# A change to a kernel

A Trainium2 kernel in raw Bass. Each change is traced through the code before it is run; then its result is given, and at the end why.

## The inputs

From the reference program:

~~~python
kernel_name = 'mk_macaron_d1_jaxref_r4_582f08'
_drawn_inputs = setup_inputs
def setup_inputs(seed: int=0):
    np.random.seed(seed)
    _w = jnp.asarray
    def _L0_attn_setup():
        import jax, jax.numpy as jnp
        import numpy as np
        B, S, HID = (2, 512, 256)
        H, DH = (16, 64)
        RAMP = 32
        NEG = -1000000000.0
        def _split_heads(x):
            b, s, _ = x.shape
            return x.reshape(b, s, H, DH).transpose(0, 2, 1, 3)
        key = jax.random.key(seed)
        ks = jax.random.split(key, 6)
        sc = 1.0 / np.sqrt(HID)
        return {'query': jax.random.normal(ks[0], (B, S, HID), dtype=jnp.float32), 'Wq': jax.random.normal(ks[1], (HID, H * DH), dtype=jnp.float32) * sc, 'Wk': jax.random.normal(ks[2], (HID, H * DH), dtype=jnp.float32) * sc, 'Wv': jax.random.normal(ks[3], (HID, H * DH), dtype=jnp.float32) * sc, 'Wo': jax.random.normal(ks[4], (H * DH, HID), dtype=jnp.float32) * sc, 'span_val': jax.random.uniform(ks[5], (1, H, 1, 1), dtype=jnp.float32, minval=0.0, maxval=0.2)}
    _L0_attn_in = _L0_attn_setup()
    def _L0_ffn_setup():
        import jax, jax.numpy as jnp
        import numpy as np
        BLOCK = 16
        _GRID = jnp.array([0.0, 0.5, 1.0, 1.5, 2.0, 3.0, 4.0, 6.0], dtype=jnp.float32)
        _MID = jnp.array([0.25, 0.75, 1.25, 1.75, 2.5, 3.5, 5.0], dtype=jnp.float32)
        def fp4_quant_dequant(x):
            shape = x.shape
            xb = x.reshape(shape[:-1] + (shape[-1] // BLOCK, BLOCK))
            scale = jnp.max(jnp.abs(xb), axis=-1, keepdims=True) / 6.0
            scale = jnp.maximum(scale, jnp.float32(1e-12))
            xn = xb / scale
            idx = jnp.searchsorted(_MID, jnp.abs(xn))
            q = _GRID[idx] * jnp.sign(xn) * scale
            return q.reshape(shape)
        def fp4_linear(x, w):
            xq = fp4_quant_dequant(x)
            wq = fp4_quant_dequant(w)
            return jnp.einsum('bsk,nk->bsn', xq, wq)
        key = jax.random.key(seed)
        k1, k2, k3, k4 = jax.random.split(key, 4)
        H, I = (256, 704)
        x = jax.random.normal(k1, (4, 1024, H), dtype=jnp.float32)
        w_gate = jax.random.normal(k2, (I, H), dtype=jnp.float32) * 0.02
        w_up = jax.random.normal(k3, (I, H), dtype=jnp.float32) * 0.02
        w_down = jax.random.normal(k4, (H, I), dtype=jnp.float32) * 0.02
        return {'x': x, 'w_gate': w_gate, 'w_up': w_up, 'w_down': w_down}
    _L0_ffn_in = _L0_ffn_setup()
    _d = {'L0_attn_query': _L0_attn_in['query'], 'L0_attn_Wq': _L0_attn_in['Wq'], 'L0_attn_Wk': _L0_attn_in['Wk'], 'L0_attn_Wv': _L0_attn_in['Wv'], 'L0_attn_Wo': _L0_attn_in['Wo'], 'L0_attn_span_val': _L0_attn_in['span_val'], 'L0_ffn_w_gate': _L0_ffn_in['w_gate'], 'L0_ffn_w_up': _L0_ffn_in['w_up'], 'L0_ffn_w_down': _L0_ffn_in['w_down']}
    _x0 = _d['L0_attn_query']
    _d['L0_attn_query'] = jax.random.normal(jax.random.fold_in(jax.random.key(seed), 1), (8, 1024, 256), dtype=_x0.dtype)
    del _x0
    return _d
def setup_inputs(seed=0):
    import zlib
    import numpy as np
    out = dict(_drawn_inputs(seed))
    spreads = {}
    factors = {'L0_attn_span_val': 24.762}
    for name, (base, spread) in spreads.items():
        noise = np.random.default_rng([zlib.crc32(name.encode()), seed]).standard_normal(out[name].shape)
        drawn = base * np.exp(spread * noise) if base else spread * noise
        out[name] = jnp.asarray(drawn.astype(out[name].dtype))
    for name, factor in factors.items():
        out[name] = (out[name] * factor).astype(out[name].dtype)
    return out
~~~

## The kernel

This version passes the check below. Parts that the changes do not touch are left out, as marked.

~~~python
from contextlib import ExitStack
import concourse.bass as bass
from concourse import mybir
F32 = mybir.dt.float32
F32R = mybir.dt.float32r
BF16 = mybir.dt.bfloat16
F16 = mybir.dt.float16
I32 = mybir.dt.int32
ALU = mybir.AluOpType
ACT = mybir.ActivationFunctionType
AX = mybir.AxisListType
P = 128
BATCH, SEQ, HID = 8, 1024, 256
HEADS, DH = 16, 64
INNER = 704
TOKENS = BATCH * SEQ
QB = 16
# ... lines 18 to 20 left out
HALF_I = INNER // 2
XB, HB = HID // QB, INNER // QB
MACROS = TOKENS // (2 * P)
UNROLL = 4
# ... lines 25 to 32 left out
QT = SEQ // P
# ... lines 34 to 49 left out
def ffn_weights(nc, ctx, args, wgt):
    sb = lambda name, shape, dt=F32: ctx.enter_context(nc.sbuf_tensor("prep_" + name, shape, dt))
    sem = Sems(nc, ctx, "prep")
# ... lines 53 to 56 left out
    amax, scale, tied, recip = (sb(n, [P, wide // QB]) for n in ("amax", "scale", "tied", "recip"))
    ident = sb("ident", [P, P])
    ps = ctx.enter_context(nc.psum_tensor("prep_ps", [P, 4, 1024], F32))
# ... lines 60 to 117 left out
    def on_tensor(pe):
        pe.wait_ge(sem("ident"), 1)
        for i, (g, k) in enumerate(groups):
# ... lines 121 to 123 left out
            for t in range(IT):
                at = t * HID + k * P if g < 2 else k * IPAD + t * P
                last = nc.tensor.transpose(ps[:, i % 4, t * P:(t + 1) * P], wq[g][:, at:at + P], ident[:])
            last.then_inc(sem("turned"), 1)
# ... lines 128 to 131 left out
            act.wait_ge(sem("turned"), i + 1)
# ... lines 133 to 136 left out
WIDE = 2 * INNER + 2 * HID
XCOL = 2 * INNER
NB = WIDE // QB
def ffn_pass(nc, tag, src, dst, dram, wgt, reload):
    with ExitStack() as ctx:
        sb = lambda name, shape, dt=F32: ctx.enter_context(nc.sbuf_tensor(f"{tag}_{name}", shape, dt))
        sem = Sems(nc, ctx, tag)
# ... lines 144 to 152 left out
        unit = sb("unit", [P, WIDE])
# ... lines 154 to 157 left out
        scale = sb("scale", [P, 2, NB])
# ... lines 159 to 165 left out
        gu_ps = ctx.enter_context(nc.psum_tensor(f"{tag}_gu_ps", [P, 4, 512], F32))
        xT_ps = ctx.enter_context(nc.psum_tensor(f"{tag}_xT_ps", [P, 512], F32))
        hT_ps = ctx.enter_context(nc.psum_tensor(f"{tag}_hT_ps", [P, 1024], F32))
        down_ps = ctx.enter_context(nc.psum_tensor(f"{tag}_down_ps", [P, 512], F32))
# ... lines 170 to 173 left out
        rows = lambda dram_ap, m: dram_ap.rearrange("(m p j) k -> m p (j k)", p=P, j=2)[m]
# ... lines 175 to 191 left out
        def _(sp):
# ... lines 193 to 209 left out
            def body(i, k, r):
# ... lines 211 to 213 left out
                done = i - 2 * UNROLL + 1
# ... lines 215 to 225 left out
        def _(dve):
# ... lines 227 to 241 left out
                    dve.wait_ge(sem("unit"), m)
# ... lines 243 to 249 left out
                    dve.wait_ge(sem("unit"), m + AHEAD_X)
# ... lines 251 to 266 left out
                nc.vector.tensor_scalar(scale[:, par, blk], amax[:, blk], SIXTH, MIN_SCALE, ALU.mult, ALU.max).then_inc(sem("scale"), 1)
# ... lines 268 to 271 left out
                                        ALU.mult).then_inc(sem("unit"), 1)
# ... lines 273 to 284 left out
            def residual(m, k, turn):
                dve.wait_ge(sem("down_done"), 2 * m + 2)
                dve.wait_ge(sem(f"res_loaded{k}"), turn * 16 + 16)
                if has(m - UNROLL):
                    dve.wait_ge(sem(f"stored{k}"), turn * 16)
                nc.vector.scalar_tensor_tensor(out=x_out[:, k, :], in0=down_ps[:], scalar=0.5, in1=x_res[:, k, :],
                                               op0=ALU.mult, op1=ALU.add).then_inc(sem("residual_done"), 1)
# ... lines 292 to 310 left out
        def _(pool):
# ... lines 312 to 319 left out
            def scale_rows(m, par):
                pool.wait_ge(sem("code"), m + 1)
                pool.wait_ge(sem("scale"), m + 1)
                if has(m - 1):
                    pool.wait_ge(sem("x_turned"), m)
                nc.gpsimd.tensor_tensor(blocks_of(x_q[:]), blocks_of(code[:, XCOL:]), per_block(scale[:, par, XCOL // QB:], 2 * XB),
                                        ALU.mult).then_inc(sem("x_q"), 1)
            def scale_inner(m, j, par):
                pool.wait_ge(sem("code"), m + AHEAD_X + 1)
                pool.wait_ge(sem("scale"), m + AHEAD_X + 1)
                if has(m - 2):
                    pool.wait_ge(sem("h_turned"), 2 * m + j - 3)
                nc.gpsimd.tensor_tensor(blocks_of(h_q[:, par, j, :INNER]), blocks_of(code[:, j * INNER:(j + 1) * INNER]),
                                        per_block(scale[:, par, j * HB:(j + 1) * HB], HB), ALU.mult).then_inc(sem("h_q"), 1)
# ... lines 334 to 343 left out
        def _(act):
            act.wait_ge(sem("ident"), 1)
            nc.scalar.activation(minus[:], ident[:], ACT.Copy, scale=-1.0).then_inc(sem("minus"), 1)
            def coarsen(i):
                a, b = set_cols(i)
                act.wait_ge(sem("unit"), i + AHEAD_X + 1)
                nc.scalar.activation(coarse[:, a:b], unit[:, a:b], ACT.Abs, scale=2.0 ** 22).then_inc(sem("coarse"), 1)
            def out_rows(m, part, par):
# ... lines 352 to 354 left out
                nc.scalar.activation(xT[part][:, par].rearrange("p k n -> p (k n)"), xT_ps[:], ACT.Copy).then_inc(sem(("xT_hi", "xT_lo")[part]), 1)
            def out_inner(m, j, part):
# ... lines 357 to 360 left out
                nc.scalar.activation(hT[part][:, j].rearrange("p k n -> p (k n)"), hT_ps[:, :IPAD], ACT.Copy).then_inc(sem(("hT_hi", "hT_lo")[part]), 1)
# ... lines 362 to 386 left out
        def _(pe):
            def turn(out, data, first, last):
                return nc.tensor.matmul(out, data, ident[:], start=first, stop=last, is_transpose=True, skip_group_check=True)
            def turn_rows(m):
# ... lines 391 to 393 left out
                for n, (kt, j) in enumerate((kt, j) for kt in range(KT) for j in range(2)):
                    last = turn(xT_ps[:, n * P:(n + 1) * P], x_q[:, j * HID + kt * P:j * HID + (kt + 1) * P], n == 0, False)
                last.then_inc(sem("x_turned"), 1)
# ... lines 397 to 400 left out
            def turn_inner(m, j, par):
# ... lines 402 to 404 left out
                for kt in range(IT):
                    last = turn(hT_ps[:, kt * P:(kt + 1) * P], h_q[:, par, j, kt * P:(kt + 1) * P], kt % 4 == 0, False)
                last.then_inc(sem("h_turned"), 1)
            def rest_inner(m, j):
                pe.wait_ge(sem("hT_hi"), 2 * m + j + 1)
                for a, b in ((0, 4), (4, IT)):
                    last = nc.tensor.matmul(hT_ps[:, a * P:b * P], minus[:], hT[0][:, j, a:b].rearrange("p k n -> p (k n)"),
                                            start=False, stop=True, skip_group_check=True)
                last.then_inc(sem("h_rest"), 1)
            def product(m, j, par, half):
                passes = [(kt, a, b) for kt in range(KT) for a, b in ((0, 0), (0, 1), (1, 0))]
                for n, (kt, a, b) in enumerate(passes):
                    for c in (2 * half, 2 * half + 1):
                        last = nc.tensor.matmul(gu_ps[:, c, 0:HALF_I], xT[a][:, par, kt, j * P:(j + 1) * P],
                                                gu[b][:, kt, c * HALF_I:(c + 1) * HALF_I],
                                                start=n == 0, stop=n == len(passes) - 1)
                last.then_inc(sem(("gate_done", "up_done")[half]), 1)
# ... lines 422 to 431 left out
            def down_product(m, j):
# ... lines 433 to 436 left out
                for n, (kt, a, b) in enumerate(passes):
                    last = nc.tensor.matmul(down_ps[:, j * HID:(j + 1) * HID], hT[a][:, j, kt, :], down[b][:, kt, :],
                                            start=n == 0, stop=n == len(passes) - 1)
                last.then_inc(sem("down_done"), 1)
# ... lines 441 to 472 left out
SUM_EPS = 1e-8
PSCALE = 2.0 ** 14
VCOLS = 2 * (DH + 1)
VPART = (VCOLS, DH + 1)
CHUNK = 512
# ... lines 478 to 492 stand in the diff
        return [(0, 0, max(w, 2 * P))]
    first = CHUNK if w - CHUNK >= 2 * P else w - 2 * P
    return [(CHUNK - first, 0, first), (CHUNK, first, w - first)]
def starts_rows(b, r):
    return isinstance(r, int) and r == 0 and not (isinstance(b, int) and b == BATCH - 1)
def pair_steps(before, after, fresh, values, rows=False):
    q, k, v, turn_o, wo, turn_x = ([(kind, c, dg) for c in range(n)] for kind, n, dg in (
        ("q", 2, 1), ("k", 2, 1), ("v", 4, 1), ("o_turn", 2, -1), ("wo", 4, -1), ("x_turn", 4, 1)))
    pieces = q + k if after else [None] * 4
    if fresh:
        pieces = turn_x + q + k + v
    if not fresh:
        pieces += v[:2] if values and after else [None] * 2
# ... lines 506 to 563 stand in the diff
    sem = Sems(nc, ctx, "pa")
    names = ("wq", "wk", "wv", "wo")
    raw = [sb("raw_" + n, [P, 2048]) for n in names]
    parts = [[sb(f"{n}_{part}", [P, 2048], F32R) for part in ("hi", "lo")] for n in ("even", "odd")]
    big = sb("big", [P, 1])
    biggest = sb("biggest", [P, 1])
    expo = sb("expo", [P, 1])
    flip = sb("flip", [P, 1])
    unscale = sb("unscale", [P, 1])
    span = sb("span", [P, HEADS])
    index = sb("index", [P, QT], I32)
    place = sb("place", [P, QT])
    mask = sb("mask", [P, QT, HEADS])
    def load(sp):
        for i, n in enumerate(names):
# ... lines 579 to 581 left out
    def store(sp):
        for order, i in enumerate((2, 0, 1, 3)):
            sp.wait_ge(sem("lo"), order + 1)
# ... lines 585 to 604 left out
    def on_pool(pool):
        nc.gpsimd.iota(index[:], [[P, QT]], base=0, channel_multiplier=1).then_inc(sem("index"), 1)
        pool.wait_ge(sem("big"), 1)
        nc.gpsimd.partition_all_reduce(biggest[:], big[:], P, bass.bass_isa.ReduceOp.max).then_inc(sem("biggest"), 1)
        for order, i in enumerate((2, 0, 1, 3)):
# ... lines 610 to 612 left out
            hi, lo = parts[order % 2]
            nc.gpsimd.tensor_tensor(lo[:], raw[i][:], hi[:].bitcast(F32), ALU.subtract).then_inc(sem("lo"), 1)
    def on_scalar(act, first):
        for order, i in list(enumerate((2, 0, 1, 3)))[2 * first:2 * first + 2]:
# ... lines 617 to 623 left out
            nc.scalar.activation(parts[order % 2][0][:], raw[i][:], ACT.Copy).then_inc(sem("hi"), 1)
    def on_vector(dve):
# ... lines 626 to 633 left out
        dve.wait_ge(sem("index"), 1)
# ... lines 635 to 648 left out
        nc.vector.tensor_scalar(raw[3][:], raw[3][:], unscale[:, 0:1], None, ALU.mult).then_inc(sem("o_scaled"), 1)
        nc.vector.tensor_scalar(raw[2][:], raw[2][:], flip[:, 0:1], None, ALU.mult).then_inc(sem("v_scaled"), 1)
    return load, store, stored, on_pool, on_vector, on_scalar
def prepare(nc, args, dram, wgt, keep):
    with ExitStack() as ctx:
# ... lines 654 to 657 left out
        def _(sp):
# ... lines 659 to 663 left out
        def _(pool):
# ... lines 665 to 667 left out
        def _(dve):
            f_vector(dve, a_vector)
        @block.tensor
        def _(pe):
            f_tensor(pe)
        @block.scalar
        def _(act):
            f_scalar(act, a_scalar)
def attention(nc, src, dst, dram, keep):
    with ExitStack() as ctx:
        sb = lambda name, shape, dt=F32: ctx.enter_context(nc.sbuf_tensor("at_" + name, shape, dt))
        pb = lambda name, shape, dt=F32: ctx.enter_context(nc.psum_tensor("at_" + name, shape, dt))
        sem = Sems(nc, ctx, "at")
# ... lines 681 to 689 left out
        xT = [sb(f"xT_{part}", [P, KT, SEQ], F32R) for part in ("hi", "lo")]
        side = {n: [sb(f"{n}_{part}", [P, SEQ], F32R) for part in ("hi", "lo")] for n in "qk"}
        q_st, kh_st, kl_st = ([[sb(f"{n}{i}{a}", [P, SEQ], F32R) for a in range(2)] for i in range(2)] for n in ("q_st", "kh_st", "kl_st"))
        v_masked = sb("v_masked", [P, QT, 4, DH])
        twin_mask = sb("twin_mask", [P, QT, 4])
        v_cols = [sb(f"v_cols{i}", [P, QT, 2, VCOLS], F16) for i in range(2)]
        neg_max = sb("neg_max", [P, 4])
# ... lines 697 to 702 stand in the diff
        o_norm = sb("o_norm", [P, QT, 2, DH])
        oT = [sb(f"oT_{part}", [P, QT, P], F32R) for part in ("hi", "lo")]
        ident, ident_b, causal = sb("ident", [P, P]), sb("ident_b", [P, P], BF16), sb("causal", [P, P], BF16)
        s_ps = [pb(f"s_ps{i}", [P, 2 * CHUNK]) for i in range(2)]
        t_ps = [pb(f"t_ps{i}", [P, CHUNK]) for i in range(2)]
        o_ps = pb("o_ps", [P, CHUNK])
        side_ps = pb("side_ps", [P, CHUNK])
        start_ps = [side_ps, t_ps[0], t_ps[1], o_ps]
        block = ctx.enter_context(nc.Block())
        seq_rows = lambda ap, b: ap.rearrange("(b j p) k -> b p j k", b=BATCH, p=P)[b]
        def over_pairs(eng, start, pair, end):
            def sequence(b, first, last):
                pair(b, 0, 0, not first, True, False, 1)
# ... lines 716 to 718 left out
                pair(b, PAIRS - 1, 1, True, not last, not last, None)
# ... lines 720 to 726 left out
        def _(sp):
# ... lines 728 to 734 left out
            def place(g, par):
# ... lines 736 to 740 left out
                                         side[n][part][a * DH:(a + 1) * DH, :].bitcast(F32)).then_inc(sem(f"{n}_placed{par}"), 16)
            def start():
                load_x(0)
                load_qk(0, 0)
                load_v(0)
# ... lines 746 to 751 stand in the diff
                sp.dma_start(acc[:], seq_rows(src, b)).then_inc(sem("acc_loaded"), 16)
            def store_acc(b, count):
                sp.wait_ge(sem("wo_added"), count * (4 * PAIRS) + AHEAD["wo_added"])
# ... lines 755 to 760 stand in the diff
                if after:
# ... lines 762 to 767 stand in the diff
                sp.wait_ge(sem("wo_added"), g * 4 - 4 + AHEAD["wo_added"])
                sp.dma_start(w_out[par][:].rearrange("p s n -> p (s n)").bitcast(F32),
                             dram["wo"][r].rearrange("p s n -> p (s n)")).then_inc(sem(f"w_out{par}"), 16)
                if isinstance(r, int) and r == 0 and before:
                    store_acc(b - 1, b)
# ... lines 773 to 780 left out
        def _(pool):
# ... lines 782 to 791 left out
            pool.sem_inc(sem("v_cols"), AHEAD["v_cols"])
            def root(n):
                pool.wait_ge(sem("var_eps"), n)
                nc.gpsimd.tensor_tensor(rstd[:], var_eps[:], power[:], ALU.pow).then_inc(sem("rstd"), 1)
            def masks(g, r):
                if g is not None:
                    pool.wait_ge(sem("v_masked"), g * 2)
                    pool.sem_inc(sem("passed_pool"), 1)
# ... lines 800 to 806 stand in the diff
                for c in range(2):
                    pool.wait_ge(sem("v_masked"), 2 * g + (2 * c + 2 - 2 * par))
                    pool.sem_inc(sem("passed_pool"), 1)
                    rows = slice(c * (QT // 2), (c + 1) * (QT // 2))
                    vm = v_masked[:, rows, 2 * par:2 * par + 2, :]
                    nc.gpsimd.tensor_copy(vc[:, rows, :, 0:DH], vm).then_inc(sem("v_hi"), 1)
                    pool.wait_ge(sem("v_hi"), 2 * g + (c + 1))
                    nc.gpsimd.tensor_tensor(vc[:, rows, :, DH + 1:2 * DH + 1], vm, vc[:, rows, :, 0:DH], ALU.subtract).then_inc(sem("v_cols"), 1)
            def outputs(g):
                pool.wait_ge(sem("o_copied"), g * NU + (NU + AHEAD["o_copied"]))
                nc.gpsimd.tensor_tensor(o_sum[:], o_raw[:, :, :DH + 1], o_raw[:, :, DH + 1:], ALU.add).then_inc(sem("o_sum"), 1)
                pool.wait_ge(sem("rden"), g + 1)
                nc.gpsimd.tensor_tensor(o_norm[:].rearrange("p j a d -> p a j d"), o_sum[:, :, :DH].rearrange("p (a j) d -> p a j d", a=2),
                                        rden[:].rearrange("p (a j) -> p a j", a=2).unsqueeze(3).broadcast_to([P, 2, QT, DH]),
                                        ALU.mult).then_inc(sem("o_norm"), 1)
# ... lines 822 to 825 left out
            def pair(b, r, par, before, after, fresh, twin):
                g = b * PAIRS + r
                if after and par == 1:
                    masks(g + 1, 0 if fresh else r + 1)
                if before:
                    outputs(g - 1)
                if after:
# ... lines 833 to 835 left out
            pool.sem_inc(sem("o_sum"), AHEAD["o_sum"])
            over_pairs(pool, start, pair, lambda: outputs(BATCH * PAIRS - 1))
        @block.tensor
        def _(pe):
# ... lines 840 to 842 left out
            def project(w, c, g, par, bank):
                wts = w_qk[par]
                passes = [(kt, s, t) for kt in range(KT) for s, t in ((0, 0), (0, 1), (1, 0))]
                for i, (kt, s, t) in enumerate(passes):
                    last = nc.tensor.matmul(bank[:], wts[:, w, s, kt, :], xT[t][:, kt, c * CHUNK:(c + 1) * CHUNK],
                                            start=i == 0, stop=i == len(passes) - 1)
                last.then_inc(sem(("q_done", "k_done")[w]), 1)
            def project_values(c, g, bank):
# ... lines 851 to 853 left out
                for half in range(2):
                    tokens = slice((2 * c + half) * P, (2 * c + half + 1) * P)
                    for i, (kt, s, t) in enumerate(passes):
                        last = nc.tensor.matmul(bank[:, half * 2 * P:(half + 1) * 2 * P], xT[t][:, kt, tokens], w_v[:, s, kt, :],
                                                start=i == 0, stop=i == len(passes) - 1)
                last.then_inc(sem("v_done"), 1)
            def piece(kind, c, g, gp, par, par_p, prev, bank=side_ps):
# ... lines 861 to 869 left out
                if kind == "x_turn":
                    if c == 0:
                        pe.wait_ge(sem("xn"), g + QT)
                    for i in range(GROUP):
                        last = nc.tensor.transpose(bank[:, i * P:(i + 1) * P],
                                                   xn[:, (c % 2) * GROUP + i, (c // 2) * P:(c // 2 + 1) * P], ident[:])
                    last.then_inc(sem("x_turned"), 1)
                    return "xT_lo", gp + (c + 1)
                if kind == "o_turn":
                    if c == 0:
                        pe.wait_ge(sem("o_norm"), gp + 1)
                    for i in range(GROUP):
                        last = nc.tensor.transpose(side_ps[:, i * P:(i + 1) * P],
                                                   o_norm[:, c * GROUP + i].rearrange("p a d -> p (a d)"), ident[:])
                    last.then_inc(sem("o_turned"), 1)
# ... lines 885 to 888 left out
                for jj in range(2):
                    passes = ((0, 0), (0, 1), (1, 0))
                    for i, (s, t) in enumerate(passes):
                        last = nc.tensor.matmul(side_ps[:, jj * HID:(jj + 1) * HID], oT[s][:, 2 * c + jj, :], w_out[par_p][:, t, :],
                                                start=i == 0, stop=i == 2)
                last.then_inc(sem("wo_done"), 1)
# ... lines 895 to 897 left out
            def scores(n, g, par):
                a, j = UNITS[n]
# ... lines 900 to 902 left out
                pe.wait_ge(sem("exp_done"), g * NU + (n - 1 + AHEAD["exp_done"]))
                chunks = score_chunks(j)
                for ci, (col, k0, w) in enumerate(chunks):
# ... lines 906 to 908 left out
                    nc.tensor.matmul(out, qs, kh_st[par][a][:, k0:k0 + w], start=True, stop=False)
                    last = nc.tensor.matmul(out, qs, kl_st[par][a][:, k0:k0 + w], start=False, stop=not lastc)
                    if lastc:
                        diag = col + j * P - k0
                        last = nc.tensor.matmul(s_ps[n % 2][:, diag:diag + P], ident_b[:], causal[:], start=False, stop=True)
                last.then_inc(sem("scores_done"), 1)
            def turn(i, g):
                n, k0, count = GROUPS[i]
                if k0 == 0:
                    pe.wait_ge(sem("exp_done"), g * NU + (n + 1 + AHEAD["exp_done"]))
                pe.wait_ge(sem("eT_lo"), g * NG + (i - 1 + AHEAD["eT_lo"]))
                for b in range(count):
                    last = nc.tensor.transpose(t_ps[i % 2][:, b * P:(b + 1) * P], e_rows[:, n % 4, (k0 + b) * P:(k0 + b + 1) * P], ident[:])
                last.then_inc(sem("turned"), 1)
            def value(i, g, par):
                n, k0, count = GROUPS[i]
                a, j = UNITS[n]
                pe.wait_ge(sem("eT_lo"), g * NG + (i + 1 + AHEAD["eT_lo"]))
# ... lines 927 to 937 stand in the diff
                for n, (kind, c) in enumerate(START_PIECES):
                    if n == 4:
                        pe.wait_ge(sem("xT_lo"), 4)
                    out.append(piece(kind, c, 0, 0, 0, 1, out[n - 4] if n >= 4 else ("consts", 3), start_ps[n % 4]))
                scores(0, 0, 0)
                scores(1, 0, 0)
            def pair(b, r, par, before, after, fresh, twin):
                g = b * PAIRS + r
                pe.wait_ge(sem("wo_added"), g * 4 - 4 + AHEAD["wo_added"])
                pe.wait_ge(sem("v_masked"), g * 2 + (2 if par else 4))
                prev = ("k_lo", 2 * g + 2)
                for kind, i, dg in pair_steps(before, after, fresh, par == 1, starts_rows(b, r)):
                    if kind == "scores":
                        scores(i, g + dg, par ^ dg)
                    elif kind == "turn":
# ... lines 953 to 958 stand in the diff
                        prev = piece(kind, i, g + 1, g - 1, 1 - par, 1 - par, prev)
            def end():
                g = BATCH * PAIRS - 1
                prev = ("wo_added", 4 * g + AHEAD["wo_added"])
                for kind, c in OUT_PIECES:
                    prev = piece(kind, c, None, g, 0, 1, prev)
            pe.sem_inc(sem("value_done"), AHEAD["value_done"])
            pe.sem_inc(sem("turned"), AHEAD["turned"])
# ... lines 967 to 969 left out
        def _(act):
            def copy_side(out, done, count, signal, scale=1.0, bank=side_ps):
                act.wait_ge(sem(done), count)
                nc.scalar.activation(out, bank[:], ACT.Copy, scale=scale).then_inc(sem(signal), 1)
            def piece(kind, c, g, gp, bank=side_ps):
# ... lines 975 to 977 left out
                elif kind == "o_turn":
                    act.wait_ge(sem("wo_added"), 4 * gp + AHEAD["wo_added"])
                    copy_side(oT[0][:, c * GROUP:(c + 1) * GROUP].rearrange("p j n -> p (j n)"), "o_turned", 2 * gp + (c + 1), "oT_hi")
                elif kind == "x_turn":
                    copy_side(xT[0][:, c // 2, (c % 2) * CHUNK:(c % 2 + 1) * CHUNK], "x_turned", g + (c + 1), "xT_hi", 1.0, bank)
            def exp(n, g, par):
                a, j = UNITS[n]
# ... lines 985 to 1014 stand in the diff
                        copy_out(i, g + dg)
                    elif kind == "x_turn_hi":
                        piece("x_turn", i, b * 4 + 4, None)
                    elif kind.endswith("_hi"):
                        piece(kind[:-3], i, g + 1, g - 1)
            def end():
                for kind, c in OUT_PIECES:
                    piece(kind, c, None, BATCH * PAIRS - 1)
            act.sem_inc(sem("exp_done"), AHEAD["exp_done"])
            act.sem_inc(sem("o_copied"), AHEAD["o_copied"])
            over_pairs(act, start, pair, end)
        @block.vector
        def _(dve):
            def split_side(out, hi, ready, count, signal, scale=1.0, bank=side_ps):
                dve.wait_ge(sem(ready), count)
                nc.vector.scalar_tensor_tensor(out=out, in0=bank[:], scalar=scale, in1=hi.bitcast(F32),
                                               op0=ALU.mult, op1=ALU.subtract).then_inc(sem(signal), 1)
            def piece(kind, c, g, gp, bank=side_ps):
                cols = slice(c * CHUNK, (c + 1) * CHUNK)
                if kind in ("q", "k"):
                    hi, lo = side[kind]
                    split_side(lo[:, cols], hi[:, cols], f"{kind}_hi", 2 * g + (c + 1), f"{kind}_lo", 1.0 / DH if kind == "q" else 1.0, bank)
                elif kind == "v":
                    dve.wait_ge(sem("v_done"), 2 * g + (c + 1))
                    dve.wait_ge(sem("twin_mask"), g + 2)
                    dve.wait_ge(sem("v_cols"), 2 * g + AHEAD["v_cols"])
                    tiles = slice(2 * c, 2 * c + 2)
                    nc.vector.tensor_tensor(v_masked[:, tiles].rearrange("p t a d -> p (t a) d"), bank[:].rearrange("p (r d) -> p r d", d=DH),
                                            twin_mask[:, tiles].rearrange("p t a -> p (t a)").unsqueeze(2).broadcast_to([P, 8, DH]),
                                            ALU.mult).then_inc(sem("v_masked"), 1)
                elif kind == "o_turn":
                    o = [oT[s][:, c * GROUP:(c + 1) * GROUP].rearrange("p j n -> p (j n)") for s in range(2)]
                    split_side(o[1], o[0], "oT_hi", 2 * gp + (c + 1), "oT_lo")
                elif kind == "x_turn":
                    out = [xT[s][:, c // 2, (c % 2) * CHUNK:(c % 2 + 1) * CHUNK] for s in range(2)]
                    split_side(out[1], out[0], "xT_hi", g + (c + 1), "xT_lo", 1.0, bank)
                elif kind == "wo":
                    dve.wait_ge(sem("wo_done"), 4 * gp + (c + 1))
                    rows = acc[:, 2 * c:2 * c + 2, :].rearrange("p j k -> p (j k)")
                    nc.vector.tensor_tensor(rows, side_ps[:], rows, ALU.add).then_inc(sem("wo_added"), 1)
            def row_max(n, g):
                a, j = UNITS[n]
                col = score_chunks(j)[0][0]
                dve.wait_ge(sem("scores_done"), g * NU + (n + 1))
                nc.vector.tensor_reduce(neg_max[:, n % 4:n % 4 + 1], s_ps[n % 2][:, col:col + P * (j + 1)], AX.X, ALU.max,
                                        negate=True).then_inc(sem("max_done"), 1)
            def turn_lo(i, g):
                n, k0, count = GROUPS[i]
# ... lines 1063 to 1068 stand in the diff
                    nc.vector.scalar_tensor_tensor(out=den[:], in0=e_sum[:, par, :], scalar=SUM_EPS * PSCALE, in1=o_sum[:, :, DH],
                                                   op0=ALU.mult, op1=ALU.add).then_inc(sem("den"), 1)
                else:
                    dve.wait_ge(sem("den"), g + 1)
                    nc.vector.reciprocal(rden[:], den[:]).then_inc(sem("rden"), 1)
            def norm_x(n, step):
# ... lines 1075 to 1078 left out
                elif step == QT:
                    dve.wait_ge(sem("stats"), n * QT)
                    dve.sem_inc(sem("passed"), 1)
# ... lines 1082 to 1085 left out
                elif step <= QT + QT // 2:
                    if step == QT + 1:
                        dve.wait_ge(sem("rstd"), n)
                    for j in range(2 * (step - QT - 1), 2 * (step - QT)):
                        nc.vector.tensor_scalar(xn[:, j, :], x[:, j, :], moments[:, j, 0:1], rstd[:, j:j + 1],
                                                ALU.subtract, ALU.mult).then_inc(sem("xn"), 1)
            def start():
                for step in range(QT + QT // 2 + 1):
                    norm_x(1, step)
                for n, (kind, c) in enumerate(START_PIECES):
# ... lines 1096 to 1101 stand in the diff
                    if kind == "norm_x":
                        norm_x(b + 2, i)
                    elif kind == "max":
# ... lines 1105 to 1110 stand in the diff
                        piece("x_turn", i, b * 4 + 4, None)
                    elif kind.endswith("_lo"):
                        if kind == "wo_lo" and i == 0:
                            dve.wait_ge(sem("acc_loaded"), b * 16 + (0 if isinstance(r, int) and r == 0 else 16))
                        piece(kind[:-3], i, g + 1, g - 1)
            def end():
                for step in range(2):
                    normalise(step, BATCH * PAIRS - 1, 1)
                for kind, c in OUT_PIECES:
                    piece(kind, c, None, BATCH * PAIRS - 1)
            nc.vector.memset(power[:], -0.5).then_inc(sem("power"), 1)
            for name in ("eT_lo", "wo_added"):
                dve.sem_inc(sem(name), AHEAD[name])
            over_pairs(dve, start, pair, end)
def macaron(nc, args, out, phases=("ffn1", "attn", "ffn2")):
    dram = {
        "gu": [nc.dram_tensor(f"gu_{part}", (P, KT, 2 * INNER), F32, kind="Internal").ap() for part in ("hi", "lo")],
        "down": [nc.dram_tensor(f"down_{part}", (P, IT, HID), F32, kind="Internal").ap() for part in ("hi", "lo")],
# ... lines 1129 to 1132 left out
    rows = [nc.dram_tensor(f"rows{i}", (TOKENS, HID), F32, kind="Internal").ap() for i in range(2)]
    x = args["x"].rearrange("b s k -> (b s) k")
    y = out.rearrange("b s k -> (b s) k")
    with ExitStack() as ctx:
        keep = {
            "mask": ctx.enter_context(nc.sbuf_tensor("keep_mask", [P, QT, HEADS], F32)),
            "mask_hi": ctx.enter_context(nc.sbuf_tensor("keep_mask_hi", [P, QT, HEADS], F16)),
# ... lines 1140 to 1142 left out
        for n, phase in enumerate(phases):
# ... lines 1144 to 1146 left out
            else:
                with ExitStack() as weights:
                    wgt = {
                        "gu": [weights.enter_context(nc.sbuf_tensor(f"{phase}_w_gu_{part}", [P, KT, 2 * INNER], F32R)) for part in ("hi", "lo")],
                        "down": [weights.enter_context(nc.sbuf_tensor(f"{phase}_w_down_{part}", [P, IT, HID], F32R)) for part in ("hi", "lo")],
# ... lines 1152 to 1173 left out
~~~

## The check

Each version is built for the chip and then run in the instruction-level simulator with its race detector on. The run must end, and the outputs must be finite and agree with the reference within bounds. A version can fail by a data race, a semaphore race, a deadlock, NaN or inf, wrong values, a read of memory that it has not written, or a refusal by the build. The simulator fills memory that was never written with NaN and refuses most reads of bytes that still belong to an earlier tile.

## Change 1, to the kernel above

~~~diff
--- before.py
+++ after.py
@@ -478,15 +478,27 @@
 GROUP = CHUNK // P
 ORDER = (7, 0, 5, 1, 6, 3, 4, 2)
 UNITS = [(a, j) for a in range(2) for j in ORDER]
-GROUPS = [(n, k0, min(GROUP, j + 1 - k0)) for n, (a, j) in enumerate(UNITS) for k0 in range(0, j + 1, GROUP)]
-NORM = (7, 8)
+FLIPPED = (7,)
+FLIPS = [n for n, (a, j) in enumerate(UNITS) if j in FLIPPED]
+FLIP_AFTER = {n + 2: n for n in FLIPS}
+GROUPS = [(n, k0, min(GROUP, j + 1 - k0)) for n, (a, j) in enumerate(UNITS) if j not in FLIPPED for k0 in range(0, j + 1, GROUP)]
+NORM = (6, 7)
 ROWS_FROM = 8
-SLOTS = (0, 2, 4, 6, 8, 10, 11, 13, 15, 17, 19, 20, 21, 22)
-FRESH_SLOTS = (0, 1, 3, 4, 5, 7, 8, 10, 11, 12, 14, 15, 16, 18, 20, 21, 22, 23)
+SLOTS = (0, 1, 3, 5, 7, 9, 10, 11, 13, 15, 17, 18, 19, 20)
+FRESH_SLOTS = (0, 1, 2, 3, 4, 6, 7, 8, 10, 11, 12, 13, 14, 16, 18, 19, 20, 21)
 NU, NG = len(UNITS), len(GROUPS)
 LAST_GROUP = {n: i for i, (n, _, _) in enumerate(GROUPS)}
 LAG = 3
 EBUF = 6
+VALUES, COPIED = [], []
+for group, (unit, _, _) in enumerate(GROUPS):
+    VALUES.append(("group", group))
+    if LAST_GROUP[unit] == group:
+        COPIED.append(unit)
+        if unit in FLIP_AFTER:
+            VALUES.append(("flip", FLIP_AFTER[unit]))
+            COPIED.append(FLIP_AFTER[unit])
+NV = len(VALUES)
 def score_chunks(j):
     w = P * (j + 1)
     if w <= CHUNK:
@@ -506,58 +518,68 @@
     pieces += turn_o + wo if before else [None] * 6
     if not fresh:
         pieces += v[2:] if values and after else [None] * 2
-    slots = {i: [] for i in range(NG)}
+    slots = {i: [] for i in range(NG + len(FLIPS))}
     for i, piece in zip(FRESH_SLOTS if fresh else SLOTS, pieces, strict=True):
         slots[i].append(piece)
     steps, late_hi, late_lo = [], [], []
     def flush(late):
         steps.extend(late)
         late.clear()
+    def values_of(i, dg):
+        steps.append(("value", i, dg))
+        m = GROUPS[i][0]
+        if LAST_GROUP[m] == i:
+            steps.append(("copy", m, dg))
+            if m in FLIP_AFTER:
+                steps.append(("value_flip", FLIP_AFTER[m], dg))
+                steps.append(("copy", FLIP_AFTER[m], dg))
+    place = -1
     for n in range(NU):
         more = n + 2 < NU or after
         unit = ((n + 2) % NU, (n + 2) // NU)
+        soon = ((n + 1) % NU, (n + 1) // NU)
         if more:
             steps.append(("scores",) + unit)
-        for i in [i for i, (m, _, _) in enumerate(GROUPS) if m == n]:
-            first = GROUPS[i][1] == 0
+        for first, i in enumerate([i for i, (m, _, _) in enumerate(GROUPS) if m == n] or [None]):
+            place += 1
             flush(late_hi)
-            steps.append(("turn", i, 0))
-            if i or before:
-                steps.append(("lo", (i - 1) % NG, (i - 1) // NG))
+            if i is not None:
+                steps.append(("turn", i, 0))
+                if i or before:
+                    steps.append(("lo", (i - 1) % NG, (i - 1) // NG))
             flush(late_lo)
-            if first and more:
+            if not first and more:
                 steps.append(("max",) + unit)
-            if i >= LAG or before:
-                steps.append(("value", (i - LAG) % NG, (i - LAG) // NG))
-                m = GROUPS[(i - LAG) % NG][0]
-                if LAST_GROUP[m] == (i - LAG) % NG:
-                    steps.append(("copy", m, (i - LAG) // NG))
-            if before and i in NORM:
-                steps.append(("norm", NORM.index(i), -1))
-            if rows and i >= ROWS_FROM:
-                steps.append(("norm_x", i - ROWS_FROM, 1))
-            for piece in slots[i]:
+            if i is not None and (i >= LAG or before):
+                values_of((i - LAG) % NG, (i - LAG) // NG)
+            if before and place in NORM:
+                steps.append(("norm", NORM.index(place), -1))
+            if rows and place >= ROWS_FROM:
+                steps.append(("norm_x", place - ROWS_FROM, 1))
+            for piece in slots[place]:
                 flush(late_hi)
                 flush(late_lo)
                 if piece:
                     steps.append(piece)
                     late_hi.append((piece[0] + "_hi",) + piece[1:])
                     late_lo.append((piece[0] + "_lo",) + piece[1:])
+        if soon[0] in FLIPS and (soon[1] == 0 or after):
+            steps.append(("flat_lo",) + soon)
         if more:
             steps.append(("exp",) + unit)
+            if unit[0] in FLIPS:
+                steps.append(("flat_hi",) + unit)
     flush(late_hi)
     flush(late_lo)
     if not after:
         steps.append(("lo", NG - 1, 0))
         for i in range(NG - LAG, NG):
-            steps.append(("value", i, 0))
-            if LAST_GROUP[GROUPS[i][0]] == i:
-                steps.append(("copy", GROUPS[i][0], 0))
+            values_of(i, 0)
     return steps
 START_PIECES = [("x_turn", c) for c in range(4)] + [("q", 0), ("q", 1), ("k", 0), ("k", 1)] + [("v", c) for c in range(4)]
 OUT_PIECES = [("o_turn", 0), ("o_turn", 1), ("wo", 0), ("wo", 1), ("wo", 2), ("wo", 3)]
 PIECES = ("x_turn", "q", "k", "v", "o_turn", "wo")
-AHEAD = {"exp_done": 2, "eT_lo": 2, "value_done": NG + 1, "o_copied": 1, "wo_added": 5, "v_cols": 2, "turned": NG,
+AHEAD = {"exp_done": 2, "eT_lo": 2, "value_done": NV + 1, "o_copied": 1, "wo_added": 5, "v_cols": 2, "turned": NG,
          "o_sum": 1}
 def attention_weights(nc, ctx, args, dram, keep):
     sb = lambda name, shape, dt=F32: ctx.enter_context(nc.sbuf_tensor("pa_" + name, shape, dt))
@@ -697,6 +719,8 @@
         e_rows = sb("e_rows", [P, 4, SEQ])
         e_sum = sb("e_sum", [P, 2, NU])
         eT = [sb(f"eT_{part}", [P, EBUF, CHUNK], F16) for part in ("hi", "lo")]
+        e_flat = [sb(f"e_flat{f}", [P, 2, P * (UNITS[n][1] + 1)], F16) for f, n in enumerate(FLIPS)]
+        eT_flip = [sb(f"eT_flip{f}", [P, 2 * (UNITS[n][1] + 1), P], F16) for f, n in enumerate(FLIPS)]
         o_raw = sb("o_raw", [P, NU, VCOLS])
         o_sum = sb("o_sum", [P, NU, DH + 1])
         den, rden = (sb(n, [P, NU]) for n in ("den", "rden"))
@@ -746,6 +770,10 @@
                 load_qk(1, 1)
                 load_acc(0)
                 place(0, 0)
+            def flip(f, g):
+                sp.wait_ge(sem("flat_lo"), g * len(FLIPS) + f + 1)
+                sp.wait_ge(sem("value_done"), g * NV + (VALUES.index(("flip", FLIPS[f])) + 1 - NV + AHEAD["value_done"]))
+                sp.dma_start_transpose(eT_flip[f][:], e_flat[f][:].rearrange("p s k -> p (s k)")).then_inc(sem(f"flipped{f}"), 16)
             def load_x(b):
                 sp.dma_start(x[:], seq_rows(src, b)).then_inc(sem("x_loaded"), 16)
             def load_acc(b):
@@ -755,6 +783,7 @@
                 sp.dma_start(seq_rows(dst, b), acc[:]).then_inc(sem("stored"), 16)
             def pair(b, r, par, before, after, fresh, twin):
                 g = b * PAIRS + r
+                flip(0, g)
                 if isinstance(r, int) and r == 0 and not (isinstance(b, int) and b == BATCH - 1):
                     sp.wait_ge(sem("xn"), b * QT + QT)
                     load_x(b + 1)
@@ -762,6 +791,7 @@
                     sp.wait_ge(sem("k_done"), g * 2 + 2)
                     load_qk(r + 2, par)
                     place(g + 1, 1 - par)
+                flip(1, g)
                 if par == 0:
                     sp.wait_ge(sem("v_masked"), g * 2 + 4)
                     load_v(twin)
@@ -800,7 +830,7 @@
                 nc.gpsimd.tensor_copy(twin_mask[:], keep["mask"][:, :, bass.ds(r * 2, 4)]).then_inc(sem("twin_mask"), 2)
             def values(g, r, par):
                 vc = v_cols[par]
-                pool.wait_ge(sem("value_done"), g * NG - NG + AHEAD["value_done"])
+                pool.wait_ge(sem("value_done"), g * NV - NV + AHEAD["value_done"])
                 pool.sem_inc(sem("passed_pool"), 1)
                 nc.gpsimd.tensor_copy(vc[:, :, :, DH], keep["mask_hi"][:, :, bass.ds(r * 2, 2)]).then_inc(sem("v_edge"), 1)
                 nc.gpsimd.tensor_copy(vc[:, :, :, 2 * DH + 1], keep["mask_lo"][:, :, bass.ds(r * 2, 2)]).then_inc(sem("v_edge"), 1)
@@ -927,11 +957,21 @@
                 if i == 0:
                     pe.wait_ge(sem("v_cols"), 2 * g + (2 + AHEAD["v_cols"]))
                 if k0 == 0:
-                    pe.wait_ge(sem("o_copied"), g * NU + (n + AHEAD["o_copied"]))
+                    pe.wait_ge(sem("o_copied"), g * NU + (COPIED.index(n) + AHEAD["o_copied"]))
                 for b in range(count):
                     for s in range(2):
                         last = nc.tensor.matmul(o_ps[:, :VPART[s]], eT[s][:, i % EBUF, b * P:(b + 1) * P], v_cols[par][:, k0 + b, a, :VPART[s]],
                                                 start=k0 + b == 0 and s == 0, stop=k0 + b == j and s == 1)
+                last.then_inc(sem("value_done"), 1)
+            def value_flip(n, g, par):
+                a, j = UNITS[n]
+                f = FLIPS.index(n)
+                pe.wait_ge(sem(f"flipped{f}"), g * 16 + 16)
+                pe.wait_ge(sem("o_copied"), g * NU + (COPIED.index(n) + AHEAD["o_copied"]))
+                for b in range(j + 1):
+                    for s in range(2):
+                        last = nc.tensor.matmul(o_ps[:, :VPART[s]], eT_flip[f][:, s * (j + 1) + b, :], v_cols[par][:, b, a, :VPART[s]],
+                                                start=b == 0 and s == 0, stop=b == j and s == 1)
                 last.then_inc(sem("value_done"), 1)
             def start():
                 out = []
@@ -953,6 +993,8 @@
                         turn(i, g)
                     elif kind == "value":
                         value(i, g + dg, par ^ (dg & 1))
+                    elif kind == "value_flip":
+                        value_flip(i, g + dg, par ^ (dg & 1))
                     elif kind == "x_turn":
                         prev = piece(kind, i, b * QT + QT, b * 4 + 4, 1 - par, 1 - par, prev)
                     elif kind in PIECES:
@@ -985,30 +1027,45 @@
                 col = score_chunks(j)[0][0]
                 w = P * (j + 1)
                 act.wait_ge(sem("max_done"), g * NU + (n + 1))
-                act.wait_ge(sem("turned"), g * NG + (LAST_GROUP[(n - 4) % NU] + 1 + (n - 4) // NU * NG + AHEAD["turned"]))
+                if (n - 4) % NU in FLIPS:
+                    act.wait_ge(sem("flat_lo"), g * len(FLIPS) + (FLIPS.index((n - 4) % NU) + 1 + (n - 4) // NU * len(FLIPS)))
+                else:
+                    act.wait_ge(sem("turned"), g * NG + (LAST_GROUP[(n - 4) % NU] + 1 + (n - 4) // NU * NG + AHEAD["turned"]))
                 nc.scalar.activation(e_rows[:, n % 4, :w], s_ps[n % 2][:, col:col + w], ACT.Exp, bias=neg_max[:, n % 4:n % 4 + 1],
                                      accum_out=e_sum[:, par, a * QT + j:a * QT + j + 1]).then_inc(sem("exp_done"), 1)
+            def flat_hi(n, g):
+                f = FLIPS.index(n)
+                w = P * (UNITS[n][1] + 1)
+                act.wait_ge(sem("exp_done"), g * NU + (n + 1 + AHEAD["exp_done"]))
+                if not (isinstance(g, int) and g == 0):
+                    act.wait_ge(sem(f"flipped{f}"), g * 16)
+                nc.scalar.activation(e_flat[f][:, 0, :], e_rows[:, n % 4, :w], ACT.Copy, scale=PSCALE).then_inc(sem("flat_hi"), 1)
             def turn_hi(i, g):
                 n, k0, count = GROUPS[i]
                 act.wait_ge(sem("turned"), g * NG + (i + 1 + AHEAD["turned"]))
-                act.wait_ge(sem("value_done"), g * NG + (i - EBUF + 1 + AHEAD["value_done"]))
+                read = VALUES.index(("group", (i - EBUF) % NG)) + 1 + (i - EBUF) // NG * NV
+                act.wait_ge(sem("value_done"), g * NV + (read + AHEAD["value_done"]))
                 nc.scalar.activation(eT[0][:, i % EBUF, :count * P], t_ps[i % 2][:, :count * P], ACT.Copy, scale=PSCALE).then_inc(sem("eT_hi"), 1)
             def copy_out(n, g):
                 a, j = UNITS[n]
-                act.wait_ge(sem("value_done"), g * NG + (LAST_GROUP[n] + 1 + AHEAD["value_done"]))
-                if n == 0:
+                done = VALUES.index(("flip", n) if n in FLIPS else ("group", LAST_GROUP[n])) + 1
+                act.wait_ge(sem("value_done"), g * NV + (done + AHEAD["value_done"]))
+                if n == COPIED[0]:
                     act.wait_ge(sem("o_sum"), g + AHEAD["o_sum"])
                 nc.scalar.activation(o_raw[:, a * QT + j, :], o_ps[:, :VCOLS], ACT.Copy).then_inc(sem("o_copied"), 1)
             def start():
                 for n, (kind, c) in enumerate(START_PIECES):
                     piece(kind, c, 0, None, start_ps[n % 4])
                 exp(0, 0, 0)
+                flat_hi(0, 0)
                 exp(1, 0, 0)
             def pair(b, r, par, before, after, fresh, twin):
                 g = b * PAIRS + r
                 for kind, i, dg in pair_steps(before, after, fresh, par == 1, starts_rows(b, r)):
                     if kind == "exp":
                         exp(i, g + dg, par ^ dg)
+                    elif kind == "flat_hi":
+                        flat_hi(i, g + dg)
                     elif kind == "turn":
                         turn_hi(i, g)
                     elif kind == "copy":
@@ -1063,6 +1120,12 @@
                 dve.wait_ge(sem("eT_hi"), g * NG + (i + 1))
                 nc.vector.scalar_tensor_tensor(out=eT[1][:, i % EBUF, :count * P], in0=t_ps[i % 2][:, :count * P], scalar=PSCALE,
                                                in1=eT[0][:, i % EBUF, :count * P], op0=ALU.mult, op1=ALU.subtract).then_inc(sem("eT_lo"), 1)
+            def flat_lo(n, g):
+                f = FLIPS.index(n)
+                w = P * (UNITS[n][1] + 1)
+                dve.wait_ge(sem("flat_hi"), g * len(FLIPS) + f + 1)
+                nc.vector.scalar_tensor_tensor(out=e_flat[f][:, 1, :], in0=e_rows[:, n % 4, :w], scalar=PSCALE, in1=e_flat[f][:, 0, :],
+                                               op0=ALU.mult, op1=ALU.subtract).then_inc(sem("flat_lo"), 1)
             def normalise(step, g, par):
                 if step == 0:
                     dve.wait_ge(sem("o_sum"), g + (1 + AHEAD["o_sum"]))
@@ -1096,6 +1159,7 @@
                     piece(kind, c, 0, None, start_ps[n % 4])
                 row_max(0, 0)
                 row_max(1, 0)
+                flat_lo(0, 0)
             def pair(b, r, par, before, after, fresh, twin):
                 g = b * PAIRS + r
                 for kind, i, dg in pair_steps(before, after, fresh, par == 1, starts_rows(b, r)):
@@ -1105,6 +1169,8 @@
                         row_max(i, g + dg)
                     elif kind == "lo":
                         turn_lo(i, g + dg)
+                    elif kind == "flat_lo":
+                        flat_lo(i, g + dg)
                     elif kind == "norm":
                         normalise(i, g - 1, 1 - par)
                     elif kind == "x_turn_lo":
~~~

### Trace

1. The diff, hunk by hunk.
- Constants: `FLIPPED`, `FLIPS`, `FLIP_AFTER`; `GROUPS` skips j = 7; new `NORM`, `SLOTS`, `FRESH_SLOTS`, `VALUES`, `COPIED`, `NV`. `EBUF = 6` and `LAG = 3` stay.
- `pair_steps`: places instead of groups, `values_of`, steps `flat_hi`, `flat_lo`, `value_flip`; `AHEAD["value_done"]` = NV + 1.
- Buffers: `e_flat`, `eT_flip`, fp16.
- SP: `flip(f, g)` with a DMA transpose, semaphores `flipped0/1`, called twice per pair.
- Pool: the `value_done` threshold uses NV.
- PE: `o_copied` indexed by `COPIED`; new `value_flip`.
- ACT: `exp` waits on `flat_lo` for flipped rows; `flat_hi`; new thresholds in `turn_hi` and `copy_out`.
- DVE: `flat_lo`, in the start and in the pairs.

2. Constants by hand. UNITS has n = 0 and 8 with j = 7, so FLIPS = [0, 8] and FLIP_AFTER = {2: 0, 10: 8}. The other j values give 1, 2, 1, 2, 1, 2, 1 groups for j = 0, 5, 1, 6, 3, 4, 2, that is 10 per head and NG = 20 (it was 24). Group 0 is unit 1, groups 1 and 2 unit 2, 14 and 15 unit 12, 17 and 18 unit 14, 19 unit 15. NV = 22, with the flips at VALUES indices 3 and 14. COPIED begins 1, 2, 0, 3.

3. Do the slots fit? There are 22 places, 0 to 21. `SLOTS` has 14 entries for 4 + 2 + 6 + 2 pieces; `FRESH_SLOTS` has 18 for 12 + 6. The largest are 20 and 21, so the entries fit the places, and by the counts both strict zips hold. `norm_x` gets steps 0 to 13 and needs 0 to 12, which is enough.

4. Is `max` still issued once per unit? `for first, i in enumerate(... or [None])` yields 0 at a unit's first place, and `if not first and more` fires there. The count stays 16 per pair.

5. Can `e_rows` be overwritten under the flat copies? Units 0 and 8 use slot 0, next taken by units 4 and 12. `exp(4, g)` waits `flat_lo` >= 2g + 1 and `exp(12, g)` waits 2g + 2. DVE raises these after reading the row, and its `flat_lo` waits for ACT's `flat_hi`. Both readers are covered by that wait.

6. Is `e_flat` reused safely? `flat_hi(n, g)` waits `flipped{f}` >= 16g, so g full transposes have landed. DVE's write follows through `flat_hi`. For g = 0 the wait is absent and nothing earlier has used the buffer.

7. Is `eT_flip` reused safely? `flip` waits `value_done` >= 22g + index + 2. The semaphore starts at 23, so this means 22(g-1) + index + 1 real values, exactly the same flip of pair g-1. On the consuming side, `value_flip` waits `flipped{f}` >= 16g + 16. The Trainium skill's DMA page says that only the full 16 means the data has landed, and that transposes corrupt one another only across streams. All printed transposes are on SP. 2-byte elements and 128 partitions also meet its transpose limits.

8. Could SP arrive too late and hang PE? `flip(1, g)` stands behind `place(g + 1, ...)`, which needs `q` and `k` of g + 1. In a fresh pair the last `k` is at place 8, while `value_flip(8)` comes with group 12, issued at group 15, place 17. `flat_lo(8)` is emitted after unit 7. `flip(0, g)` needs `flat_lo(0, g)`, emitted at the end of pair g-1. The visible waits contain no cycle; the inside of `place` is left out.

9. Is `o_ps` protected in the new order? Unit 1 waits for 16g copies, unit 2 for 16g + 1, flip 0 for 16g + 2. `copy_out` waits for its own VALUES entry, and `n == COPIED[0]` moves the `o_sum` wait to unit 1, now the first `o_raw` writer of a pair. Each reuse matches a copy.

10. `v_cols`: Pool waits `value_done` >= 22g + 1, that is 22(g-1) real values, all of pairs up to g-2, which last used this parity. The flips are counted in.

11. Now `eT`. The write is `eT[0][:, i % EBUF, :count * P]`, the read `eT[s][:, i % EBUF, ...]`, with i restarting at 0 in each pair. With NG = 24 the modulus wrapped evenly. Now 20 % 6 = 2. Who last held slot 0 when group 0 of pair g is written? In pair g-1 slot 0 held groups 0, 6, 12 and 18. The last holder is group 18, not group 14, which sat in slot 2.

12. Which wait guards that write? `read = VALUES.index(("group", (i - EBUF) % NG)) + 1 + (i - EBUF) // NG * NV`. For i = 0 this is group 14 of pair g-1. VALUES.index of group 14 is 16, so read = 17 - 22 = -5, and the wait asks for real values 22(g-1) + 17. Group 18 has index 20 and would need 22(g-1) + 21. The threshold is four values short.

13. Does another order close it? At a boundary the PE steps are `turn(0)`, `value(17, g-1)`, then at the next place `turn(1)`, `value(18, g-1)`, then `turn(2)`, `value(19, g-1)`. ACT's `turn_hi(0, g)` needs only `turned` for group 0 and the threshold above. It comes before the copy of unit 14, whose wait on `value(18, g-1)` is therefore too late. `turned` for group 0 is raised before `value(18, g-1)` is issued. The ring reuse is the only path that should order the two, and it names the wrong group.

14. Do the bytes overlap? Group 0 has count 1 and writes columns 0:128 of slot 0. Group 18 (unit 14, j = 4, k0 = 4) has count 1 and reads columns 0:128 of slot 0. The overlap is complete. Group 1 against group 19 is the same in slot 1: it waits for group 15 while group 19 is read at i = 2. DVE's `turn_lo(0, g)` overwrites `eT[1]` slot 0 after `eT_hi`, also with no wait on group 18. For i = 6 and above inside one pair, i - 6 is the true holder, so the fault is at pair boundaries, first at g = 1.

15. Space: the printed attention and kept SBUF tensors, the unprinted kept `mask_lo` taken as 256 bytes, come to about 170,704 bytes per partition, `e_flat` and `eT_flip` adding 16,384 of them. The x, xn, acc and weight buffers are declared in omitted lines; if they take about 40,960 bytes the sum is near 211,700 against about 212,800. The total cannot be completed from the printed lines, so a refusal is possible but not shown.

16. Weighing: the flip path, the copies and `v_cols` are closed by waits. The `eT` ring is not. ACT and DVE overwrite slots 0 and 1 while PE reads of groups 18 and 19 of the previous pair are still pending, on every pair boundary. Values would also be wrong, but the unordered write and read are met first. The forecast is a data race in SBUF on `eT`, with a refusal for space a distant second.

Verdict before the run: it fails with a data race (chance of passing: 4 in 100).

### Result

The version failed with a data race.

~~~text
RaceCondition: Single-core race (core 0)
READ(at_eT_hi) without proper synchronization with prior op WRITE(at_eT_hi) which is Activation instruction #372, but this READ is only synchronized with Activation instructions through #371.
Prior Instruction I-12271 : ACT Activation wait:S[at_value_done]>=R[Activation_tmp_12268] out=[dt.float16@at_eT_hi_set:[[3072, 128], [1, 128]]] in=[dt.float32@at_t_ps0_set:[[512, 128], [1, 128]], 0, 16384, 0] func=ActivationFunctionType.Copy  update:S[at_eT_hi]++1
Current Instruction I-5908 :  PE Matmult wait:S[at_eT_lo]>=R[PE_tmp_5905] out=[dt.float32@at_o_ps_set:[[512, 128], [1, 130]]] in=[dt.float16@at_v_cols0_set+1170:[[2080, 128], [1, 130]], dt.float16@at_eT_hi_set:[[3072, 128], [1, 128]]] start_tensor_calc=False stop_tensor_calc=False tile_size=(128, 128) tile_position=(0, 0) 
~~~

## Trying a fix

Steps 11 to 14 found it: Activation #372 is `turn_hi(0, g)` writing `at_eT_hi` slot 0; the Matmult at `at_v_cols0`+1170 is group 18. `EBUF` must divide the new `NG` = 20; 5 mends index, threshold and `eT[1]` together, without more space.

~~~diff
--- before.py
+++ after.py
@@ -490,5 +490,5 @@
 LAST_GROUP = {n: i for i, (n, _, _) in enumerate(GROUPS)}
 LAG = 3
-EBUF = 6
+EBUF = 5
 VALUES, COPIED = [], []
 for group, (unit, _, _) in enumerate(GROUPS):
~~~

With 20 % 5 = 0, group `i - EBUF` is the slot's true last holder at pair boundaries too: group 0 waits for group 15, in slot 0. The smaller ring cannot stall: PE issues `value(i - 5)` two turns before `value(i - 3)`, and its copies stand earlier on ACT. `eT` shrinks by 2,048 bytes per partition, and the build already passed. Wrong values from the transpose layout remain the main risk, since the race stopped the run before any comparison. Chance of passing: 80 in 100.

The patched version passed the check.

The passing run shows no race, no wrong value and no deadlock; the patched version was not run on a chip. The patch cures the fault and gives up one slot of `eT`. The smaller ring adds no order: the wait of `turn_hi(i)` on `turned` already puts it after `value(i - 4)`, since PE issues that before `turn(i)` and its matmuls complete in order. "`EBUF` must divide" is too strong: what is needed is that each write is ordered after the slot's last read, as seven slots with a wait on the true last holder would do by the printed order, if the space allows. With six slots that wait would hang: `turn_hi(1, g)` would wait for `value(19, g-1)`, which waits for the copy of unit 14, and that copy stands behind `turn_hi(1, g)` on ACT.

## Why change 1 failed

The rule comes from the code: the write that reuses a ring slot must be ordered after the slot's last reader, by its reuse wait or by another order. With i restarting in every pair the expression `i - EBUF` names that reader across a boundary when the group count is a multiple of the ring size. Before the change 24 % 6 = 0, so the old threshold `g * NG + (i - EBUF + 1 + AHEAD["value_done"])` named the true last reader.

A chip is exposed too: the Trainium skill's architecture page says engines run in parallel and unsynchronised access to the same memory is a real hazard. Whether a chip would give a wrong value was not tried.

The trace in hindsight. The forecast was right. Steps 11 to 13 decided it, and they hold; step 14 named the bytes that the message shows. Step 15 rested on assumed sizes of omitted buffers; its doubt is settled, since the failing version was built and reached the race detector. Step 8 left the inside of `place` open; the patched version ran to the end with the same flip order, so no deadlock came of it there. The group 1 against group 19 case in step 14 is the same fault in slot 1, and the patched version does not have it: with five slots group 1 waits for group 16, the last holder of slot 1.

To carry over. When a change alters the number of items per loop trip that pass through a ring indexed by `i % EBUF` with i restarting each trip, check that the ring size divides the new count, or that each write after the boundary is ordered after the slot's true last reader without closing a cycle of waits.
